# A change to a kernel

A Trainium2 kernel in raw Bass. Each change is traced through the code before it is run; then its result is given, and at the end why.

## The inputs

From the reference program:

~~~python
kernel_name = 'mk_macaron_d2_jaxref_r8_d88f5c'
~~~

The reference program's inputs, by name, type and shape:

~~~text
L0_attn_x: float32 [1, 1024, 256]
L0_attn_in_proj_w: float32 [10272, 256]
L0_attn_conv_w: float32 [6144, 1, 4]
L0_attn_conv_b: float32 [6144]
L0_attn_dt_bias: float32 [32]
L0_attn_A_log: float32 [32]
L0_attn_D: float32 [32]
L0_attn_norm_w: float32 [4096]
L0_attn_out_proj_w: float32 [256, 4096]
L0_ffn_Wr: float32 [256, 1]
L0_ffn_br: float32 [1]
L0_ffn_W1: float32 [256, 1024]
L0_ffn_b1: float32 [1024]
L0_ffn_W2: float32 [1024, 256]
L0_ffn_b2: float32 [256]
L1_attn_wq: float32 [256, 16, 128]
L1_attn_wk: float32 [256, 16, 128]
L1_attn_wv: float32 [256, 16, 128]
L1_attn_wo: float32 [16, 128, 256]
L1_ffn_in_gamma: float32 [256]
L1_ffn_in_beta: float32 [256]
L1_ffn_agg_w: float32 [256, 256]
L1_ffn_agg_b: float32 [256]
L1_ffn_pn_gamma: float32 [256]
L1_ffn_pn_beta: float32 [256]
L1_ffn_d1_w: float32 [256, 1024]
L1_ffn_d1_b: float32 [1024]
L1_ffn_d2_w: float32 [1024, 256]
L1_ffn_d2_b: float32 [256]
L1_ffn_bc_w: float32 [256, 256]
L1_ffn_bc_b: float32 [256]
L1_ffn_gate_w: float32 [256, 256]
L1_ffn_gate_b: float32 [256]
L1_ffn_out_gamma: float32 [256]
L1_ffn_out_beta: float32 [256]
~~~

## The kernel

This version passes the check below. Parts that the changes do not touch are left out, as marked.

~~~python
from contextlib import ExitStack
import concourse.bass as bass
from concourse import mybir
F32 = mybir.dt.float32
ALU = mybir.AluOpType
ACT = mybir.ActivationFunctionType
AX = mybir.AxisListType
P = 128
T = 1024
E = 256
NT = T // P
KT = E // P
TOPK = P
DFF = 1024
FT = DFF // P
HM, GM = 32, 8
CONV = 4
XTILE, BTILE, CTILE = HM, 2 * HM, 2 * HM + GM
CW = CONV + 1
# ... lines 20 to 26 stand in the diff
        open_sems = []
        def sems(phase, names):
            S = {n: nc.alloc_semaphore(phase + "_" + n) for n in names.split()}
            open_sems.extend(S.values())
            return S
        def end_phase():
            nc.clear_and_free_semaphores(list(open_sems))
            open_sems.clear()
# ... lines 35 to 37 left out
        x_sb = sb("x_sb", NT * E)
        xn_sb = sb("xn_sb", NT * E)
        xnT_sb = sb("xnT_sb", KT * T)
        X = x_sb[:, :].rearrange("p (t e) -> p t e", t=NT)
        XN = xn_sb[:, :].rearrange("p (t e) -> p t e", t=NT)
        XNT = xnT_sb[:, :].rearrange("p (k t) -> p k t", k=KT)
        ident = sb("ident", P)
        ones = sb("ones", P)
        upto = sb("upto", P)
        after = sb("after", P)
        slots = sb("slots", P)
        causal = sb("causal", P)
        ARENA = 46200
        arena = sb("arena", ARENA)
        psum = ctx.enter_context(nc.psum_tensor("psum", [P, 8 * BANK], F32))
        class Region:
            def __init__(self):
                self.at = 0
            def __call__(self, cols):
                self.at += cols
                assert self.at <= ARENA, self.at
                return arena[:, self.at - cols:self.at]
        def bank(b, n=1):
            return psum[:, b * BANK:(b + n) * BANK]
        def row(ap):
            return ap.rearrange("(a d) -> a d", a=1).to_broadcast([P, ap.shape[0]])
        def proj(pe, dst, lhs, rhs, n):
            for k in range(n):
                last = pe.matmul(dst, lhs(k), rhs(k), start=(k == 0), stop=(k == n - 1))
            return last
        def credit(g, spare, pairs):
            for i, (s, n) in enumerate(pairs):
                g.memset(spare[:, i:i + 1], 0.0).then_inc(s, n)
        LN = "stats aggr ve sd rstd xn tr xnT"
        def ln_region(take):
            return {"st": take(NT * 6).rearrange("p (t s) -> p t s", t=NT),
                    "mv": take(NT * 2).rearrange("p (t s) -> p t s", t=NT),
                    "ve": take(NT), "sd": take(NT), "rstd": take(NT)}
        def ln_dve(v, S, M, src, dst, eps, tiles=NT):
            for t in range(tiles):
                v.bn_stats(M["st"][:, t, :], src[:, t, :]).then_inc(S["stats"], 1)
            v.wait_ge(S["stats"], tiles)
            for t in range(tiles):
                v.bn_aggr(M["mv"][:, t, :], M["st"][:, t, :]).then_inc(S["aggr"], 1)
            v.wait_ge(S["aggr"], tiles)
            v.tensor_scalar(M["ve"], M["mv"][:, :, 1], eps, None, ALU.add).then_inc(S["ve"], 1)
            v.wait_ge(S["sd"], 1)
            v.reciprocal(M["rstd"], M["sd"]).then_inc(S["rstd"], 1)
            v.wait_ge(S["rstd"], 1)
            for t in range(tiles):
                v.tensor_scalar(dst[:, t, :], src[:, t, :], M["mv"][:, t, 0:1], M["rstd"][:, t:t + 1],
                                ALU.subtract, ALU.mult).then_inc(S["xn"], 1)
        def ln_sqrt(act, S, M):
            act.wait_ge(S["ve"], 1)
            nc.scalar.activation(M["sd"], M["ve"], ACT.Sqrt).then_inc(S["sd"], 1)
        def ln_pe(pe, S):
            for g in range(NT // 2):
                pe.wait_ge(S["xn"], 2 * g + 2)
                if g >= 2:
                    pe.wait_ge(S["xnT"], g - 1)
                for k in range(KT):
                    for h in range(2):
                        last = pe.transpose(bank(g % 2)[:, (2 * k + h) * P:(2 * k + h + 1) * P],
                                            XN[:, 2 * g + h, k * P:(k + 1) * P], ident[:, :])
                last.then_inc(S["tr"], 1)
        def ln_copy(act, S):
            for g in range(NT // 2):
                act.wait_ge(S["tr"], g + 1)
                nc.scalar.copy(XNT[:, :, 2 * g * P:(2 * g + 2) * P],
                               bank(g % 2).rearrange("p (k t) -> p k t", k=KT)).then_inc(S["xnT"], 1)
        def topk_ffn(name, first):
            take = Region()
            S = sems(name, LN + " w r x const wr lcol lb ltr lmax rank rk sel selT seltr selTev wexp wz zs z rz cw"
                     " g gc up hT dn ol sc res half prod")
            M = ln_region(take)
            w1 = take(KT * DFF).rearrange("p (k f) -> p k f", k=KT)
# ... lines 114 to 128 left out
            with nc.Block() as block:
                @block.sync
                def _(sp):
                    if first:
                        for t in range(NT):
                            sp.dma_start(X[:, t, :], A["x"][t * P:(t + 1) * P, :]).then_inc(S["x"], 16)
                    sp.dma_start(wr, row(A["Wr"])).then_inc(S["r"], 16)
                    sp.dma_start(br, row(A["br"])).then_inc(S["r"], 16)
                    sp.dma_start(b2, row(A["b2"])).then_inc(S["r"], 16)
                    sp.dma_start(b1, A["b1"]).then_inc(S["r"], 16)
                    sp.dma_start(w1, A["W1"].rearrange("(k p) f -> p k f", p=P)).then_inc(S["w"], 16)
                    sp.dma_start(w2, A["W2"].rearrange("(k p) e -> p k e", p=P)).then_inc(S["w"], 16)
                if first:
                    @block.gpsimd
                    def _(g):
                        g.memset(ones[:, :], 1.0).then_inc(S["const"], 1)
                        g.memset(causal[:, :], 0.0).then_inc(S["const"], 1)
# ... lines 146 to 157 left out
                def _(v):
# ... lines 159 to 175 left out
                    for t in range(NT):
# ... lines 177 to 182 left out
                        v.scalar_tensor_tensor(prod2[:, T:T + P], lrow[:, t * P:(t + 1) * P], lcol[:, t:t + 1],
                                               after[:, :], ALU.is_equal, ALU.mult,
                                               accum_out=parts[:, 2, t:t + 1]).then_inc(S["rank"], 1)
# ... lines 186 to 221 left out
                def _(act):
                    ln_sqrt(act, S, M)
                    act.wait_ge(S["lmax"], 1)
                    nc.scalar.activation(wexp, lcol, ACT.Exp, bias=nmax[:, 0:1]).then_inc(S["wexp"], 1)
                    for f in range(FT):
                        act.wait_ge(S["up"], f + 1)
                        nc.scalar.activation(hT[:, f, :], bank(2 + f % 2)[:, 0:TOPK], ACT.Gelu,
                                             bias=b1[:, f:f + 1]).then_inc(S["hT"], 1)
# ... lines 230 to 265 left out
        def mamba():
# ... lines 267 to 274 left out
            spare = take(32)
# ... lines 276 to 280 left out
            common = take.at
# ... lines 282 to 298 left out
            def conv_newest(act, S, b, tile, raw, at=0):
                nc.scalar.copy(raw[:, CONV - 1:], bank(at, 2)).then_inc(S["raw"], 1)
                nc.scalar.activation(xT[:, b, :], bank(at, 2), ACT.Identity, bias=tap_of(tile, CONV),
                                     scale=tap_of(tile, CONV - 1)).then_inc(S["c"], 1)
# ... lines 303 to 310 left out
            M = ln_region(take)
# ... lines 312 to 332 left out
                def _(g):
                    g.memset(raw[:, 0:CONV - 1], 0.0).then_inc(S["pad"], 1)
                    g.memset(raw2[:, 0:CONV - 1], 0.0).then_inc(S["pad"], 1)
                    credit(g, spare, [(S2["pj"], 2), (S2["c"], 2), (S2["cbp"], 2), (S2["btok"], 1), (S2["cb"], 1)]
                           + [(S3[n], 1) for n in "c st y yd ds sg u ad vr vv op oc ec".split()]
                           + [(S3[n], 2) for n in "px pg".split()])
# ... lines 339 to 399 left out
            with nc.Block() as block:
                @block.sync
                def _(sp):
                    for i in range(2):
                        sp.dma_start(wx[:, i, :, :], A["w_in"][first_tile[i]]).then_inc(S["w" + str(i)], 16)
                    with sp.Fori(0, GM) as g:
                        for i in range(2):
                            sp.wait_ge(S["pj"], g * 2 + i + 3)
                            sp.dma_start(wx[:, i, :, :], group_tile(g + 1, i)).then_inc(S["w" + str(i)], 16)
                def project(pe, g, i):
                    pe.wait_ge(S["w" + str(i)], g * 16 + 16)
                    pe.wait_ge(S["c"], g * 2 + i + 1)
                    channels(pe, wx[:, i, :, :], 2 * i).then_inc(S["pj"], 1)
# ... lines 413 to 445 left out
                def _(act):
                    for i in range(2):
                        newest(act, 0, i)
                    act.wait_ge(S["conv"], 1)
                    nc.scalar.activation(bT[:, 0, :], xT[:, 0, :], ACT.Silu).then_inc(S["xt"], 1)
                    act.wait_ge(S["conv"], 2)
                    nc.scalar.activation(CT[:, 0, :], xT[:, 1, :], ACT.Silu).then_inc(S["xt"], 1)
                    with act.Fori(0, GM // 2) as it:
                        for j in range(2):
                            g = it * 2 + j
                            for i in range(2):
                                act.wait_ge(S["xt"], g * 2 + i + 1)
                                newest(act, g + 1, i)
                            silus(act, g + 1, 1 - j)
# ... lines 460 to 481 left out
            wo = take(4 * E).rearrange("p (j e) -> p j e", j=4)
# ... lines 483 to 491 left out
            with nc.Block() as block:
                @block.sync
                def _(sp):
                    sp.dma_start(wx[:, 0, :, :], A["w_in"][XTILE]).then_inc(S["wx0"], 16)
                    sp.dma_start(cumrow[:, 0, :], cum_rows[0:1, :].to_broadcast([P, T])).then_inc(S["cr0"], 16)
                    with sp.Fori(0, PASSES) as it:
                        for j in range(OCT):
                            K, b = it * OCT + j, j % 2
                            if j % 4 == 1:
                                G = it * 2 + j // 4
# ... lines 502 to 618 left out
                def _(v):
# ... lines 620 to 627 left out
                    def normalise(G):
                        v.wait_ge(S["vr"], G + 2)
                        v.tensor_scalar(ve, bank(6)[:, 0:NT], 1.0 / (4 * P), 1e-6, ALU.mult, ALU.add).then_inc(S["vv"], 1)
                        v.wait_ge(S["sd"], G + 1)
                        v.reciprocal(rr, sd).then_inc(S["rr"], 1)
                        v.wait_ge(S["rr"], G + 1)
                        for t in range(NT):
                            v.wait_ge(S["op"], G * NT + (t + 2))
                            v.scalar_tensor_tensor(X[:, t, :], bank(7 - t % 2)[:, 0:E], rr[:, t:t + 1], X[:, t, :],
                                                   ALU.mult, ALU.add).then_inc(S["oc"], 1)
# ... lines 638 to 672 left out
        def ponder_ffn(name, last_phase):
# ... lines 674 to 677 left out
            M, MO = ln_region(take), ln_region(take)
# ... lines 679 to 694 left out
            with nc.Block() as block:
                @block.sync
                def _(sp):
# ... lines 698 to 700 left out
                    sp.dma_start(d1_b, A["d1_b"]).then_inc(S["r"], 16)
                    for dst, src in ((agg, "agg_w"), (gw, "gate_w"), (d1, "d1_w"), (d2, "d2_w"), (bcw, "bc_w")):
                        sp.dma_start(dst, A[src].rearrange("(k p) f -> p k f", p=P)).then_inc(S["w"], 16)
                    if last_phase:
                        for t in range(NT):
                            sp.wait_ge(S["fin"], t + 1)
                            sp.dma_start(out[t * P:(t + 1) * P, :], X[:, t, :]).then_inc(S["st"], 16)
                        sp.wait_ge(S["st"], 16 * NT)
                @block.gpsimd
                def _(g):
                    g.memset(mean_w, 1.0 / E).then_inc(S["pad"], 1)
                    g.memset(negmean_w, -1.0 / E).then_inc(S["pad"], 1)
                def col_ln_dve(v, src, n, gamma, beta):
                    v.wait_ge(S["m"], n + 1)
                    v.tensor_scalar(dev, src, bank(2)[:, 0:1], None, ALU.add).then_inc(S["d"], 1)
                    v.wait_ge(S["d"], n + 1)
                    v.tensor_tensor(dsq, dev, dev, ALU.mult).then_inc(S["q"], 1)
                    v.wait_ge(S["vr"], n + 1)
                    v.tensor_scalar(var, bank(3)[:, 0:1], 1e-6, None, ALU.add).then_inc(S["ve2"], 1)
                    v.wait_ge(S["sd2"], n + 1)
                    v.reciprocal(vrs, vsd).then_inc(S["rc"], 1)
                    v.wait_ge(S["rc"], n + 1)
                    v.scalar_tensor_tensor(tn, dev, vrs[:, 0:1], gamma, ALU.mult, ALU.mult).then_inc(S["n"], 1)
                    v.wait_ge(S["n"], n + 1)
                    v.tensor_tensor(tt, tn, beta, ALU.add).then_inc(S["t"], 1)
# ... lines 726 to 728 left out
                def col_ln_pe(pe, src, n):
                    proj(pe, bank(2)[:, 0:1], lambda k: negmean_w, lambda k: src[:, k:k + 1], KT).then_inc(S["m"], 1)
                    pe.wait_ge(S["q"], n + 1)
                    proj(pe, bank(3)[:, 0:1], lambda k: mean_w, lambda k: dsq[:, k:k + 1], KT).then_inc(S["vr"], 1)
                newest = XNT[:, :, T - 1]
                @block.tensor
                def _(pe):
                    ln_pe(pe, S)
                    pe.wait_ge(S["xnT"], NT // 2)
# ... lines 738 to 740 left out
                    def gates(g):
                        if g >= 2:
                            pe.wait_ge(S["gs"], g - 1)
                        for h in range(2):
                            t = 2 * g + h
                            last = proj(pe, bank(6 + g % 2)[:, h * E:(h + 1) * E],
                                        lambda k: XNT[:, k, t * P:(t + 1) * P], lambda k: gw[:, k, :], KT)
# ... lines 748 to 751 left out
                    for m in range(KT):
                        last = proj(pe, bank(4)[:, m:m + 1], lambda k: agg[:, k, m * P:(m + 1) * P],
                                    lambda k: tt[:, k:k + 1], KT)
                    last.then_inc(S["ap"], 1)
                    with pe.Fori(0, 4) as i:
# ... lines 757 to 759 left out
                        for f in range(FT):
                            last = proj(pe, bank(5)[:, f:f + 1], lambda k: d1[:, k, f * P:(f + 1) * P],
                                        lambda k: tt[:, k:k + 1], KT)
                        last.then_inc(S["up"], 1)
                        pe.wait_ge(S["h"], i + 1)
                        for m in range(KT):
                            last = proj(pe, bank(4)[:, m:m + 1], lambda k: d2[:, k, m * P:(m + 1) * P],
# ... lines 767 to 769 left out
                    proj(pe, bank(3)[:, 0:E], lambda k: th[:, k:k + 1].to_broadcast([P, P]), lambda k: bcw[:, k, :],
                         KT).then_inc(S["bc"], 1)
                @block.scalar
                def _(act):
                    ln_sqrt(act, S, M)
                    ln_copy(act, S)
                    col_ln_act(act, 0)
                    act.wait_ge(S["gs"], NT // 2)
                    nc.scalar.activation(SG, SG, ACT.Sigmoid).then_inc(S["sg"], 1)
                    with act.Fori(0, 4) as i:
                        col_ln_act(act, i + 1)
                        act.wait_ge(S["hb"], i + 1)
                        nc.scalar.activation(hh, hb, ACT.Gelu).then_inc(S["h"], 1)
                    ln_sqrt(act, SO, MO)
                @block.vector
                def _(v):
                    ln_dve(v, S, M, X, XN, 1e-5)
                    v.wait_ge(S["r"], 16 * 6)
                    col_ln_dve(v, newest, 0, in_g, in_b)
                    for g in range(NT // 2):
                        v.wait_ge(S["gp"], g + 1)
                        v.tensor_tensor(SG[:, 2 * g:2 * g + 2, :], bank(6 + g % 2).rearrange("p (t e) -> p t e", t=2),
                                        gb.unsqueeze(1).to_broadcast([P, 2, E]), ALU.add).then_inc(S["gs"], 1)
                    v.wait_ge(S["ap"], 1)
                    v.tensor_tensor(th, bank(4)[:, 0:KT], agg_b, ALU.add).then_inc(S["th"], 1)
                    v.wait_ge(S["th"], 1)
                    with v.Fori(0, 4) as i:
                        v.tensor_tensor(th2, th, d2_b, ALU.add).then_inc(S["b1"], 1)
                        col_ln_dve(v, th, i + 1, pn_g, pn_b)
                        v.wait_ge(S["up"], i + 1)
                        v.tensor_tensor(hb, bank(5)[:, 0:FT], d1_b, ALU.add).then_inc(S["hb"], 1)
                        v.wait_ge(S["dn"], i + 1)
                        v.wait_ge(S["b1"], i + 1)
                        v.tensor_tensor(th, bank(4)[:, 0:KT], th2, ALU.add).then_inc(S["th"], 1)
                        v.wait_ge(S["th"], i + 2)
                    v.wait_ge(S["bc"], 1)
                    v.tensor_tensor(bcrow, bank(3)[:, 0:E], bcb, ALU.add).then_inc(S["bcr"], 1)
                    v.wait_ge(S["bcr"], 1)
                    v.wait_ge(S["sg"], 1)
                    v.tensor_tensor(SG, SG, wide(bcrow), ALU.mult).then_inc(S["mul"], 1)
                    v.wait_ge(S["mul"], 1)
                    v.tensor_tensor(SG, SG, XN, ALU.add).then_inc(S["out"], 1)
                    v.wait_ge(S["out"], 1)
                    ln_dve(v, SO, MO, SG, SG, 1e-6)
                    v.wait_ge(SO["xn"], NT)
                    v.tensor_tensor(SG, SG, wide(out_g), ALU.mult).then_inc(S["og"], 1)
                    v.wait_ge(S["og"], 1)
                    v.tensor_tensor(SG, SG, wide(out_b), ALU.add).then_inc(S["ob"], 1)
                    v.wait_ge(S["ob"], 1)
                    for t in range(NT):
                        v.scalar_tensor_tensor(X[:, t, :], SG[:, t, :], 0.5, X[:, t, :], ALU.mult,
# ... lines 821 to 1076 stand in the diff
        end_phase()
        topk_ffn("fb", False)
        end_phase()
        ponder_ffn("pa", False)
        end_phase()
        attention()
        end_phase()
        ponder_ffn("pb", True)
def kernel(**inputs):
    import numpy as np
    import concourse.bacc as bacc
    from concourse.bass_utils import run_bass_kernel_spmd
    def f(name):
        return np.ascontiguousarray(inputs[name])
    def columns(name):
# ... lines 1092 to 1104 stand in the diff
        "W2": f("L0_ffn_W2"), "b2": f("L0_ffn_b2"),
        "w_in": np.concatenate([tiles, tiles[:1]]), "w_dt": w_in[-HM:].T,
# ... lines 1107 to 1114 stand in the diff
        "d1_b": columns("L1_ffn_d1_b"), "gate_b": f("L1_ffn_gate_b"), "bc_b": f("L1_ffn_bc_b"),
        "out_g": f("L1_ffn_out_gamma"), "out_b": f("L1_ffn_out_beta"),
        "agg_w": f("L1_ffn_agg_w"), "gate_w": f("L1_ffn_gate_w"), "d1_w": f("L1_ffn_d1_w"), "d2_w": f("L1_ffn_d2_w"),
        "bc_w": f("L1_ffn_bc_w"),
    }
    arrays = {n: np.ascontiguousarray(a) for n, a in arrays.items()}
    nc = bacc.Bacc("TRN2", target_bir_lowering=False, num_devices=1)
    A = {n: nc.dram_tensor("in_" + n, a.shape, mybir.dt.from_np(a.dtype), kind="ExternalInput").ap()
         for n, a in arrays.items()}
    A["cum_rows"] = nc.dram_tensor("cum_rows", ((HM + 1) * NT, P), F32, kind="Internal").ap()
    out = nc.dram_tensor("out_x", (T, E), F32, kind="ExternalOutput").ap()
    build(nc, A, out)
    r = run_bass_kernel_spmd(nc, [{"in_" + n: a for n, a in arrays.items()}], core_ids=[0])
    return r.results[0]["out_x"].reshape(1, T, E)
~~~

## The check

Each version is built for the chip and then run in the instruction-level simulator with its race detector on. The run must end, and the outputs must be finite and agree with the reference within bounds. A version can fail by a data race, a semaphore race, a deadlock, NaN or inf, wrong values, a read of memory that it has not written, or a refusal by the build. The simulator fills memory that was never written with NaN and refuses most reads of bytes that still belong to an earlier tile.

## Change 1, to the kernel above

~~~diff
--- before.py
+++ after.py
@@ -20,7 +20,6 @@
 NH = 16
 HALF = T // 2
 BANK = 512
-ATTN_SCALE = 1.0 / 128.0
 NEG = -1e30
 def build(nc, A, out):
     with ExitStack() as ctx:
@@ -821,256 +820,257 @@
                                                ALU.add).then_inc(S["fin"], 1)
         def attention():
             take = Region()
-            V = take(NH * NT * P).rearrange("p (t n) -> p t n", t=NT)
+            S = sems("ah", LN + " w0 w1 wo tab pq t1 t2 rd vp vc sc msk mx ex rcp no tr2 ta tw tv pv oe op oa")
+            M = ln_region(take)
+            spare = take(16)
             OT = take(NH * T).rearrange("p (h t) -> p h t", h=NH)
-            common = take.at
-            S = sems("av", LN + " w vp vc")
-            SA = sems("ah", "w0 w1 tab pq t1 t2 rd sc msk mx nb ex rcp tr tev pv oe")
-            SW = sems("ao", "w p a")
-            M = ln_region(take)
-            wv = take(KT * NH * P).rearrange("p (k n) -> p k n", k=KT)
-            spare = take(8)
-            NB = NH * P // BANK
+            wo = take(NH * E).rearrange("p (h e) -> p h e", h=NH)
+            cos_t, sin_t = take(T), take(T)
+            wqkv = take(6 * E).rearrange("p (b u k d) -> p b u k d", b=2, u=3, k=KT)
+            qk = take(4 * T).rearrange("p (b u t) -> p b u t", b=2, u=2)
+            V = take(2 * T).rearrange("p (b t d) -> p b t d", b=2, t=NT)
+            turn = take(2 * HALF).rearrange("p (b t) -> p b t", b=2)
+            pr = take(2 * T).rearrange("p (b t) -> p b t", b=2)
+            PT = take(2 * T).rearrange("p (b t) -> p b t", b=2)
+            nmx, rsum, rinv = take(2), take(2), take(2)
+            NU = 4
+            FOUR = BANK // P
+            LATE = NT - FOUR
+            HALFP = P // 2
+            w_o = A["wo"].rearrange("(h p) e -> p h e", p=P)
             with nc.Block() as block:
                 @block.sync
                 def _(sp):
-                    sp.dma_start(wv, A["wv"].rearrange("(k p) n -> p k n", p=P)).then_inc(S["w"], 16)
-                @block.gpsimd
-                def _(g):
-                    credit(g, spare, [(SA[s], n) for s, n in (("pq", 1), ("t2", 2), ("rd", 2), ("ex", 2), ("tr", 1), ("tev", 1), ("pv", 2), ("oe", 2))])
-                @block.vector
-                def _(v):
-                    ln_dve(v, S, M, X, XN, 1e-5)
+                    sp.dma_start(wqkv[:, 0, :, :, :], A["w_qkv"][0]).then_inc(S["w0"], 16)
+                    sp.dma_start(cos_t, A["cos"]).then_inc(S["tab"], 16)
+                    sp.dma_start(sin_t, A["sin"]).then_inc(S["tab"], 16)
+                    sp.dma_start(wqkv[:, 1, :, :, :], A["w_qkv"][1]).then_inc(S["w1"], 16)
+                    with sp.Fori(0, NH // 2 - 1) as it:
+                        for j in range(2):
+                            h = it * 2 + j
+                            sp.wait_ge(S["vp"], (h + 1) * NU)
+                            sp.dma_start(wqkv[:, j, :, :, :], A["w_qkv"][bass.ds(h + 2, 1)]
+                                         .rearrange("o p u k d -> p (o u) k d")).then_inc(S["w" + str(j)], 16)
+                            if j == 0:
+                                sp.dma_start(wo[:, bass.ds(h, 2), :], w_o[:, bass.ds(h, 2), :]).then_inc(S["wo"], 16)
+                    sp.dma_start(wo[:, NH - 2:, :], w_o[:, NH - 2:, :]).then_inc(S["wo"], 16)
+                def project(pe, f, b, u, loads):
+                    if u == 0:
+                        pe.wait_ge(S["w" + str(b)], loads * 16)
+                    pe.wait_ge(S["t2"], f * NU + (u + 1))
+                    if u < 2 and not (isinstance(f, int) and f == 0):
+                        pe.wait_ge(S["tv"], f * FOUR + (u - 3))
+                    proj(pe, bank(u % 2), lambda k: wqkv[:, b, u // 2, k, :],
+                         lambda k: XNT[:, k, u % 2 * HALF:(u % 2 + 1) * HALF], KT).then_inc(S["pq"], 1)
+                def project_v(pe, f, b, u):
+                    pe.wait_ge(S["vc"], f * NU + (u + 1))
+                    for t in range(2):
+                        last = proj(pe, bank(7)[:, (2 + t) * P:(3 + t) * P],
+                                    lambda k: XNT[:, k, (2 * u + t) * P:(2 * u + t + 1) * P],
+                                    lambda k: wqkv[:, b, 2, k, :], KT)
+                    last.then_inc(S["vp"], 1)
+                def heads(engine, first, step, last):
+                    first()
+                    with engine.Fori(0, NH // 2 - 1) as it:
+                        for j in range(2):
+                            for i in range(1, NT):
+                                step(it * 2 + j, j, i, True, None)
+                            step(it * 2 + (j + 1), 1 - j, 0, True, it + 2)
+                    for j in range(2):
+                        for i in range(1, NT):
+                            step(NH - 2 + j, j, i, j == 0, None)
+                        if j == 0:
+                            step(NH - 1, 1, 0, False, None)
+                    last()
+                @block.tensor
+                def _(pe):
+                    def scores(h, j, i):
+                        n = h * NT + i
+                        if i == 0:
+                            pe.wait_ge(S["rd"], (h + 1) * NU + 2)
+                        pe.wait_ge(S["ex"], n + 1)
+                        for lo in range(0, (i + 1) * P, BANK):
+                            hi = min(lo + BANK, (i + 1) * P)
+                            last = pe.matmul(bank(2 + i % 2 * 2, 2)[:, lo:hi], qk[:, j, 0, i * P:(i + 1) * P],
+                                             qk[:, j, 1, lo:hi], start=True, stop=True)
+                        last.then_inc(S["sc"], 1)
+                    def transposed(h, i, rotations):
+                        n = h * NT + i
+                        pe.wait_ge(S["no"], n + 1)
+                        pe.wait_ge(S["ta"], n + 1)
+                        for c in range(0, min(FOUR, i + 1)):
+                            last = pe.transpose(bank(6)[:, c * P:(c + 1) * P], pr[:, i % 2, c * P:(c + 1) * P],
+                                                ident[:, :])
+                        last.then_inc(S["tr2"], 1)
+                        if i >= LATE:
+                            if i < LATE + 2:
+                                pe.wait_ge(S["t2"], rotations)
+                            pe.wait_ge(S["tv"], h * FOUR + (i - LATE + 1))
+                            for c in range(FOUR, i + 1):
+                                last = pe.transpose(bank(i % 2)[:, (c - FOUR) * P:(c - FOUR + 1) * P],
+                                                    pr[:, i % 2, c * P:(c + 1) * P], ident[:, :])
+                            last.then_inc(S["tw"], 1)
+                    def outputs(h, j, i):
+                        if i == 0:
+                            pe.wait_ge(S["vc"], (h + 1) * NU + 1)
+                        n = h * NT + i
+                        pe.wait_ge(S["oe"], n + 1)
+                        pe.wait_ge(S["ta"], n + 2)
+                        for c in range(i + 1):
+                            if c == FOUR:
+                                pe.wait_ge(S["tv"], h * FOUR + (i - LATE + 3))
+                            last = pe.matmul(bank(7)[:, 0:P], V[:, j, c, :],
+                                             PT[:, i % 2, c * P:(c + 1) * P], start=(c == 0), stop=(c == i))
+                        last.then_inc(S["pv"], 1)
+                    def step(h, j, i, more, loads):
+                        if i + 1 < NT:
+                            scores(h, j, i + 1)
+                        elif more:
+                            scores(h + 1, 1 - j, 0)
+                        if more and i < NU:
+                            project(pe, h + 1, 1 - j, i, loads)
+                        if i:
+                            outputs(h, j, i - 1)
+                        elif not (isinstance(h, int) and h == 0):
+                            outputs(h - 1, 1 - j, NT - 1)
+                        if more and i < NU:
+                            project_v(pe, h + 1, 1 - j, i)
+                        transposed(h, i, (h + 2 if more else h + 1) * NU + 2)
+                    def first():
+                        ln_pe(pe, S)
+                        pe.wait_ge(S["xnT"], NT // 2)
+                        for u in range(NU):
+                            project(pe, 0, 0, u, 1)
+                        for u in range(NU):
+                            project_v(pe, 0, 0, u)
+                        scores(0, 0, 0)
+                        step(0, 0, 0, True, 1)
+                    def last_step():
+                        outputs(NH - 1, 1, NT - 1)
+                        pe.wait_ge(S["wo"], NH // 2 * 16)
+                        pe.wait_ge(S["oe"], NH * NT + 1)
+                        for t in range(NT):
+                            if t >= 2:
+                                pe.wait_ge(S["oa"], t - 1)
+                            proj(pe, bank(2 + t % 2)[:, 0:E], lambda h: OT[:, h, t * P:(t + 1) * P],
+                                 lambda h: wo[:, h, :], NH).then_inc(S["op"], 1)
+                    heads(pe, first, step, last_step)
                 @block.scalar
                 def _(act):
-                    ln_sqrt(act, S, M)
-                    ln_copy(act, S)
-                    for n in range(NT * NB):
-                        act.wait_ge(S["vp"], n + 1)
-                        nc.scalar.copy(V[:, n // NB, n % NB * BANK:(n % NB + 1) * BANK], bank(4 + n % 4)).then_inc(S["vc"], 1)
-                @block.tensor
-                def _(pe):
-                    ln_pe(pe, S)
-                    pe.wait_ge(S["xnT"], NT // 2)
-                    pe.wait_ge(S["w"], 16)
-                    for n in range(NT * NB):
-                        if n >= 4:
-                            pe.wait_ge(S["vc"], n - 3)
-                        t = n // NB
-                        proj(pe, bank(4 + n % 4), lambda k: XNT[:, k, t * P:(t + 1) * P],
-                             lambda k: wv[:, k, n % NB * BANK:(n % NB + 1) * BANK], KT).then_inc(S["vp"], 1)
-            take.at = common
-            S = SA
-            cos_t, sin_t = take(T), take(T)
-            wqk = take(4 * E).rearrange("p (b u k d) -> p b u k d", b=2, u=2, k=KT)
-            qk = take(4 * T).rearrange("p (b u t) -> p b u t", b=2, u=2)
-            turn = take(2 * HALF).rearrange("p (b t) -> p b t", b=2)
-            pr = take(2 * T).rearrange("p (b t) -> p b t", b=2)
-            PT = take(2 * T).rearrange("p (b t) -> p b t", b=2)
-            oS = take(T)
-            nmx, nb, rsum, rinv = take(2), take(2), take(2), take(2)
-            NU = 4
-            TG = 14
-            groups, outs, m = {}, {}, 0
-            for i in range(NT):
-                groups[i] = [(m, 0, min(4, i + 1))]
-                m += 1
-                if i == 5:
-                    outs[i] = (m, 0)
-                    m += 1
-                if i >= 4:
-                    groups[i].append((m, 4, i + 1))
-                    m += 1
-            outs[NT] = (m, 4)
-            m += 1
-            assert m == TG
-            HALFP = P // 2
-            with nc.Block() as block:
-                @block.sync
-                def _(sp):
-                    sp.dma_start(wqk[:, 0, :, :, :], A["w_qk"][0]).then_inc(S["w0"], 16)
-                    sp.dma_start(cos_t, A["cos"]).then_inc(S["tab"], 16)
-                    sp.dma_start(sin_t, A["sin"]).then_inc(S["tab"], 16)
-                    with sp.Fori(0, NH // 2) as it:
-                        for j in range(2):
-                            h = it * 2 + j
-                            sp.wait_ge(S["pq"], h * NU + 1)
-                            sp.dma_start(wqk[:, 1 - j, :, :, :], A["w_qk"][bass.ds(h + 1, 1)]
-                                         .rearrange("o p u k d -> p (o u) k d")).then_inc(S["w" + str(1 - j)], 16)
-                def project(pe, f, b, u):
-                    r = f * NU + u
-                    pe.wait_ge(S["t2"], r + 1)
-                    proj(pe, bank(u % 2), lambda k: wqk[:, b, u // 2, k, :],
-                         lambda k: XNT[:, k, u % 2 * HALF:(u % 2 + 1) * HALF], KT).then_inc(S["pq"], 1)
-                @block.tensor
-                def _(pe):
-                    pe.wait_ge(S["w0"], 16)
-                    for u in range(NU):
-                        project(pe, 0, 0, u)
-                    with pe.Fori(0, NH // 2) as it:
-                        for j in range(2):
-                            h = it * 2 + j
-                            def scores(i):
-                                n = h * NT + i
-                                pe.wait_ge(S["ex"], n + 1)
-                                base = 2 + i % 2 * 2
-                                for lo in range(0, (i + 1) * P, BANK):
-                                    hi = min(lo + BANK, (i + 1) * P)
-                                    last = pe.matmul(bank(base, 2)[:, lo:hi], qk[:, j, 0, i * P:(i + 1) * P],
-                                                     qk[:, j, 1, lo:hi], start=True, stop=True)
-                                last.then_inc(S["sc"], 1)
-                            def transposed(i, q):
-                                n = h * NT + i
-                                m, lo, hi = groups[i][q]
-                                pe.wait_ge(S["ex"], n + 3)
-                                pe.wait_ge(S["tev"], h * TG + (m + 1))
-                                for c in range(lo, hi):
-                                    last = pe.transpose(bank(6)[:, (c - lo) * P:(c - lo + 1) * P],
-                                                        pr[:, i % 2, c * P:(c + 1) * P], ident[:, :])
-                                last.then_inc(S["tr"], 1)
-                            def outputs(i, q):
-                                n = h * NT + i
-                                m, lo, hi = groups[i][q]
-                                if q == 0:
-                                    pe.wait_ge(S["oe"], n + 2)
-                                pe.wait_ge(S["tev"], h * TG + (m + 2))
-                                for c in range(lo, hi):
-                                    last = pe.matmul(bank(7)[:, 0:P], PT[:, i % 2, c * P:(c + 1) * P],
-                                                     V[:, c, bass.ds(h * P, P)], start=(c == 0), stop=(c == i))
-                                if hi == i + 1:
-                                    last.then_inc(S["pv"], 1)
-                            def turned_outputs(m, lo):
-                                pe.wait_ge(S["oe"], h * NT + (lo + 6))
-                                pe.wait_ge(S["tev"], h * TG + (m + 1))
-                                for c in range(lo, lo + 4):
-                                    last = pe.transpose(bank(6)[:, (c - lo) * P:(c - lo + 1) * P],
-                                                        oS[:, c * P:(c + 1) * P], ident[:, :])
-                                last.then_inc(S["tr"], 1)
-                            pe.wait_ge(S["rd"], (h + 1) * NU + 2)
-                            scores(0)
-                            pe.wait_ge(S["w" + str(1 - j)], (it + 1 if j == 0 else it + 2) * 16)
-                            for i in range(NT):
-                                if i + 1 < NT:
-                                    scores(i + 1)
-                                if i < NU:
-                                    project(pe, h + 1, 1 - j, i)
-                                if i:
-                                    outputs(i - 1, 0)
-                                transposed(i, 0)
-                                if i and len(groups[i - 1]) > 1:
-                                    outputs(i - 1, 1)
-                                if i in outs:
-                                    turned_outputs(*outs[i])
-                                if len(groups[i]) > 1:
-                                    transposed(i, 1)
-                            for q in range(2):
-                                outputs(NT - 1, q)
-                            turned_outputs(*outs[NT])
-                @block.scalar
-                def _(act):
-                    with act.Fori(0, NH // 2) as it:
-                        for j in range(2):
-                            h = it * 2 + j
-                            def out_tile(i):
-                                act.wait_ge(S["pv"], h * NT + (i + 3))
-                                act.wait_ge(S["rcp"], h * NT + (i + 1))
-                                nc.scalar.activation(oS[:, i * P:(i + 1) * P], bank(7)[:, 0:P], ACT.Copy,
-                                                     scale=rinv[:, i % 2:i % 2 + 1]).then_inc(S["oe"], 1)
-                            def out_rows(m, lo):
-                                act.wait_ge(S["tr"], h * TG + (m + 2))
-                                nc.scalar.copy(OT[:, bass.ds(h, 1), lo * P:(lo + 4) * P]
-                                               .rearrange("p o t -> p (o t)"), bank(6)).then_inc(S["tev"], 1)
-                            def turned(i, q):
-                                m, lo, hi = groups[i][q]
-                                act.wait_ge(S["tr"], h * TG + (m + 2))
-                                nc.scalar.copy(PT[:, i % 2, lo * P:hi * P], bank(6)[:, 0:(hi - lo) * P])\
-                                  .then_inc(S["tev"], 1)
-                            for i in range(NT):
-                                n, b = h * NT + i, i % 2
-                                act.wait_ge(S["nb"], n + 1)
-                                nc.scalar.activation(pr[:, b, 0:(i + 1) * P], bank(2 + 2 * b, 2)[:, 0:(i + 1) * P],
-                                                     ACT.Exp, bias=nb[:, b:b + 1], scale=ATTN_SCALE,
-                                                     accum_out=rsum[:, b:b + 1]).then_inc(S["ex"], 1)
-                                turned(i, 0)
-                                if i:
-                                    out_tile(i - 1)
-                                if i in outs:
-                                    out_rows(*outs[i])
-                                if len(groups[i]) > 1:
-                                    turned(i, 1)
-                            out_tile(NT - 1)
-                            out_rows(*outs[NT])
+                    def exponentials(h, i):
+                        n, b = h * NT + i, i % 2
+                        act.wait_ge(S["mx"], n + 1)
+                        act.wait_ge(S["tr2"], n + 1)
+                        if i >= LATE + 2 or i < 2:
+                            act.wait_ge(S["tw"], h * FOUR + (i - LATE + 1 if i >= 2 else i + 1))
+                        nc.scalar.activation(pr[:, b, 0:(i + 1) * P], bank(2 + 2 * b, 2)[:, 0:(i + 1) * P],
+                                             ACT.Exp, bias=nmx[:, b:b + 1], accum_out=rsum[:, b:b + 1])\
+                          .then_inc(S["ex"], 1)
+                    def turned(h, i):
+                        n = h * NT + i
+                        act.wait_ge(S["tr2"], n + 3)
+                        act.wait_ge(S["pv"], n + 1)
+                        w = min(FOUR, i + 1) * P
+                        nc.scalar.copy(PT[:, i % 2, 0:w], bank(6)[:, 0:w]).then_inc(S["ta"], 1)
+                    def output(h, i):
+                        act.wait_ge(S["pv"], h * NT + (i + 3))
+                        nc.scalar.copy(OT[:, bass.ds(h, 1), i * P:(i + 1) * P].rearrange("p o t -> p (o t)"),
+                                       bank(7)[:, 0:P]).then_inc(S["oe"], 1)
+                    def values(f, b, u):
+                        act.wait_ge(S["vp"], f * NU + (u + 1))
+                        nc.scalar.copy(V[:, b, 2 * u:2 * u + 2, :],
+                                       bank(7)[:, 2 * P:4 * P].rearrange("p (t d) -> p t d", t=2)).then_inc(S["vc"], 1)
+                    def step(h, j, i, more, loads):
+                        if i + 1 < NT:
+                            exponentials(h, i + 1)
+                        elif more:
+                            exponentials(h + 1, 0)
+                        if i:
+                            output(h, i - 1)
+                        elif not (isinstance(h, int) and h == 0):
+                            output(h - 1, NT - 1)
+                        if more and i < NU:
+                            values(h + 1, 1 - j, i)
+                        turned(h, i)
+                    def first():
+                        ln_sqrt(act, S, M)
+                        ln_copy(act, S)
+                        for u in range(NU):
+                            values(0, 0, u)
+                        exponentials(0, 0)
+                        step(0, 0, 0, True, 1)
+                    heads(act, first, step, lambda: output(NH - 1, NT - 1))
                 @block.gpsimd
                 def _(g):
                     def add(f, b, u):
-                        r = f * NU + u
-                        g.wait_ge(S["t2"], r + 3)
+                        g.wait_ge(S["t2"], f * NU + (u + 3))
                         dst = qk[:, b, u // 2, u % 2 * HALF:(u % 2 + 1) * HALF]
                         g.tensor_tensor(dst, dst, turn[:, u % 2, :], ALU.add).then_inc(S["rd"], 1)
-                    for u in range(NU):
-                        add(0, 0, u)
-                    with g.Fori(0, NH // 2) as it:
-                        for j in range(2):
-                            for u in range(NU):
-                                add(it * 2 + j + 1, 1 - j, u)
+                    def step(h, j, i, more, loads):
+                        if more and i < NU:
+                            add(h + 1, 1 - j, i)
+                    def first():
+                        credit(g, spare, [(S[s], n) for s, n in (("t2", 2), ("rd", 2), ("vc", 1), ("ex", 2), ("tr2", 2),
+                                                                 ("ta", 1), ("tw", 2), ("tv", 2), ("pv", 2), ("oe", 1))])
+                        for u in range(NU):
+                            add(0, 0, u)
+                        step(0, 0, 0, True, 1)
+                    heads(g, first, step, lambda: None)
                 @block.vector
                 def _(v):
                     def rotate(f, b, u):
                         r = f * NU + u
                         cols_ = slice(u % 2 * HALF, (u % 2 + 1) * HALF)
-                        v.wait_ge(S["pq"], r + 2)
+                        v.wait_ge(S["pq"], r + 1)
                         v.tensor_tensor(qk[:, b, u // 2, cols_], bank(u % 2), cos_t[:, cols_], ALU.mult).then_inc(S["t1"], 1)
                         v.wait_ge(S["rd"], r + 1)
                         v.tensor_tensor(turn[0:HALFP, u % 2, :], bank(u % 2)[HALFP:P, :], sin_t[HALFP:P, cols_],
                                         ALU.mult).then_inc(S["t1"], 1)
                         v.tensor_tensor(turn[HALFP:P, u % 2, :], bank(u % 2)[0:HALFP, :], sin_t[0:HALFP, cols_],
                                         ALU.mult).then_inc(S["t2"], 1)
-                    v.wait_ge(S["tab"], 32)
-                    for u in range(NU):
-                        rotate(0, 0, u)
-                    with v.Fori(0, NH // 2) as it:
-                        for j in range(2):
-                            h = it * 2 + j
-                            for i in range(NT):
-                                n = h * NT + i
-                                b = i % 2
-                                s = bank(2 + 2 * b, 2)
-                                v.wait_ge(S["sc"], n + 1)
-                                v.tensor_tensor(s[:, i * P:(i + 1) * P], s[:, i * P:(i + 1) * P], causal[:, :],
-                                                ALU.add).then_inc(S["msk"], 1)
-                                v.wait_ge(S["msk"], n + 1)
-                                v.tensor_reduce(nmx[:, b:b + 1], s[:, 0:(i + 1) * P], AX.X, ALU.max,
-                                                negate=True).then_inc(S["mx"], 1)
-                                v.wait_ge(S["mx"], n + 1)
-                                v.tensor_scalar(nb[:, b:b + 1], nmx[:, b:b + 1], ATTN_SCALE, None,
-                                                ALU.mult).then_inc(S["nb"], 1)
-                                if i < NU:
-                                    rotate(h + 1, 1 - j, i)
-                                for q in ([i - 1] if i else []) + ([i] if i == NT - 1 else []):
-                                    v.wait_ge(S["ex"], h * NT + (q + 3))
-                                    v.wait_ge(S["oe"], h * NT + (q + 1))
-                                    v.reciprocal(rinv[:, q % 2:q % 2 + 1], rsum[:, q % 2:q % 2 + 1])\
-                                     .then_inc(S["rcp"], 1)
-            take.at = common
-            wo = take(NH * E).rearrange("p (h e) -> p h e", h=NH)
-            S = SW
-            with nc.Block() as block:
-                @block.sync
-                def _(sp):
-                    sp.dma_start(wo, A["wo"].rearrange("(h p) e -> p h e", p=P)).then_inc(S["w"], 16)
-                @block.tensor
-                def _(pe):
-                    pe.wait_ge(S["w"], 16)
-                    for t in range(NT):
-                        if t >= 2:
-                            pe.wait_ge(S["a"], t - 1)
-                        proj(pe, bank(t % 2)[:, 0:E], lambda h: OT[:, h, t * P:(t + 1) * P], lambda h: wo[:, h, :],
-                             NH).then_inc(S["p"], 1)
-                @block.vector
-                def _(v):
-                    for t in range(NT):
-                        v.wait_ge(S["p"], t + 1)
-                        v.tensor_tensor(X[:, t, :], X[:, t, :], bank(t % 2)[:, 0:E], ALU.add).then_inc(S["a"], 1)
+                    def maximum(h, i):
+                        n, b = h * NT + i, i % 2
+                        s = bank(2 + 2 * b, 2)
+                        v.wait_ge(S["sc"], n + 1)
+                        v.tensor_tensor(s[:, i * P:(i + 1) * P], s[:, i * P:(i + 1) * P], causal[:, :],
+                                        ALU.add).then_inc(S["msk"], 1)
+                        v.wait_ge(S["msk"], n + 1)
+                        v.tensor_reduce(nmx[:, b:b + 1], s[:, 0:(i + 1) * P], AX.X, ALU.max,
+                                        negate=True).then_inc(S["mx"], 1)
+                    def normalise(h, i):
+                        n, b = h * NT + i, i % 2
+                        v.wait_ge(S["ex"], n + 3)
+                        v.reciprocal(rinv[:, b:b + 1], rsum[:, b:b + 1]).then_inc(S["rcp"], 1)
+                        v.wait_ge(S["rcp"], n + 1)
+                        v.tensor_scalar(pr[:, b, 0:(i + 1) * P], pr[:, b, 0:(i + 1) * P], rinv[:, b:b + 1], None,
+                                        ALU.mult).then_inc(S["no"], 1)
+                    def turned(h, i):
+                        v.wait_ge(S["tw"], h * FOUR + (i - LATE + 3))
+                        v.wait_ge(S["pv"], h * NT + (i + 1))
+                        w = (i + 1 - FOUR) * P
+                        v.tensor_copy(PT[:, i % 2, FOUR * P:(i + 1) * P], bank(i % 2)[:, 0:w]).then_inc(S["tv"], 1)
+                    def step(h, j, i, more, loads):
+                        normalise(h, i)
+                        if i + 1 < NT:
+                            maximum(h, i + 1)
+                        elif more:
+                            maximum(h + 1, 0)
+                        if more and i < NU:
+                            rotate(h + 1, 1 - j, i)
+                        if i >= LATE:
+                            turned(h, i)
+                    def first():
+                        ln_dve(v, S, M, X, XN, 1e-5)
+                        v.wait_ge(S["tab"], 32)
+                        for u in range(NU):
+                            rotate(0, 0, u)
+                        maximum(0, 0)
+                        step(0, 0, 0, True, 1)
+                    def last_step():
+                        for t in range(NT):
+                            v.wait_ge(S["op"], t + 1)
+                            v.tensor_tensor(X[:, t, :], X[:, t, :], bank(2 + t % 2)[:, 0:E], ALU.add).then_inc(S["oa"], 1)
+                    heads(v, first, step, last_step)
         topk_ffn("fa", True)
         end_phase()
         mamba()
@@ -1092,13 +1092,13 @@
         return f(name).reshape(-1, P).T
     w_in = f("L0_attn_in_proj_w")
     tiles = w_in[:-HM].reshape(-1, P, KT, P).transpose(0, 3, 2, 1)
-    wq, wk = (f(n).reshape(KT, P, NH, P).transpose(2, 1, 0, 3) for n in ("L1_attn_wq", "L1_attn_wk"))
-    w_qk = np.stack([wq, wk], axis=2)
+    w_qkv = np.stack([f("L1_attn_" + n).reshape(KT, P, NH, P).transpose(2, 1, 0, 3) for n in ("wq", "wk", "wv")], axis=2)
     conv = np.concatenate([f("L0_attn_conv_w")[:, 0, :], f("L0_attn_conv_b")[:, None]], axis=1)
     half = P // 2
     freqs = np.power(np.float32(10000.0), -np.arange(half, dtype=np.float32) / np.float32(half))
     rad = (np.arange(T, dtype=np.float32)[:, None] * freqs[None, :]).astype(np.float32).T
-    cos, sin = np.cos(rad).astype(np.float32), np.sin(rad).astype(np.float32)
+    mult = np.sqrt(np.float32(1.0 / 128.0))
+    cos, sin = np.cos(rad).astype(np.float32) * mult, np.sin(rad).astype(np.float32) * mult
     arrays = {
         "x": f("L0_attn_x").reshape(T, E),
         "Wr": f("L0_ffn_Wr").reshape(E), "br": f("L0_ffn_br"), "W1": f("L0_ffn_W1"), "b1": columns("L0_ffn_b1"),
@@ -1107,8 +1107,7 @@
         "conv": np.concatenate([conv, conv[:P]]),
         "dt_bias": f("L0_attn_dt_bias"), "A_log": f("L0_attn_A_log"), "D": f("L0_attn_D"),
         "norm_w": columns("L0_attn_norm_w"), "w_out": f("L0_attn_out_proj_w").T,
-        "w_qk": np.concatenate([w_qk, w_qk[:1]]),
-        "wv": f("L1_attn_wv").reshape(E, NH * P), "wo": f("L1_attn_wo").reshape(NH * P, E),
+        "w_qkv": w_qkv, "wo": f("L1_attn_wo").reshape(NH * P, E),
         "cos": np.concatenate([cos, cos]), "sin": np.concatenate([sin, -sin]),
         "cols": np.stack([columns(n) for n in ("L1_ffn_in_gamma", "L1_ffn_in_beta", "L1_ffn_agg_b", "L1_ffn_pn_gamma",
                                                "L1_ffn_pn_beta", "L1_ffn_d2_b")], axis=1),
~~~

### Trace

1. The hunks, in order.
   - `ATTN_SCALE` is removed.
   - `attention()` becomes one Block with one semaphore set "ah". It has new arena tiles (`wo`, `wqkv`, a double-buffered `V`) and new helpers on all five engines.
   - PSUM use: banks 0/1 for q/k projections and late transposes, 2 to 5 for scores, 6 for early transposes, 7 for outputs (columns 0:128) and V projections (columns 256:512).
   - On the host, `w_qkv` is stacked from three weights, cos and sin are multiplied by sqrt(1/128), and `wv`/`w_qk` leave `arrays`.

2. Space in columns: LN 88, spare 16, OT 16384, wo 4096, tables 2048, wqkv 1536, qk 4096, V 2048, turn 1024, pr 2048, PT 2048, small 6. That sums to 35438, below 46200. `credit` uses 10 of the 16 spare columns.

3. Host values. Each weight becomes (16,128,2,128), and the stack on axis 2 gives (16,128,3,2,128), which matches `[p,u,k,d]`. Both q and k carry sqrt(1/128), so the score carries 1/128. `bias=nmx` is therefore the right shift without a scale.

4. Weight loads. Could a reload overwrite a head still in use? The load of head h+2 into buffer j waits `vp >= (h+1)*4`, the last V projection of head h. That projection follows the head's q/k matmuls on TensorE, where matmuls complete in program order. For it=6, j=1 the load is head 15, and `project` waits buffer 1 for `loads*16` = 8*16, which is one initial load plus seven. `wo` gets 7+1 loads, and the wait is 128. Counts agree.

5. Credits. Could an engine's increment meet a wait meant for a credit? `transposed` increments `tr2` after `ta >= 1`, and the `ta` credit follows that of `tr2` on GpSimd. `turned` on VectorE needs `pv >= 5`, behind the credits. Values need `vp`, which needs `vc >= 1`. `rotate` waits `rd >= 1`, credited after `t2`. The first exponential waits `tw >= 1`, later than the `ex` credit. No ambiguous wait appears.

6. Banks 0/1. Head f=1, u=0 waits `t2 >= 5`: 2 credits plus rotations 0 to 2, so bank 0 was read. Its `tv >= 1` is a credit. For f=2, u=0 the wait is `tv >= 5`, which is 2 plus turns i=4,5,6 of head 0; that covers bank 0's last reader. Late transposes at i=4,5 wait for all rotations of the next head: for h=0, `t2 >= 10` = 2+8. At i=6, `tv >= 3` covers i=4. Each is closed at whole-bank width.

7. Scores, `pr` and `rsum`. `scores` n waits `ex >= n+1`, so exponential n-2 is done with the banks and `nmx`. Exponential n waits `tr2 >= n+1`, so early transposes of n-2 are done. For i=6, `tw >= 4h+3` covers late i=4; for i=0 of head 1, `tw >= 5` covers i=6 of head 0. `normalise` waits `ex >= n+3` and `rcp >= n+1`, and the transposes wait `no >= n+1`. The reciprocal of n overwrites `rinv` only after `tr2`, which followed `no` of n-2.

8. `PT` and bank 6. ACT's copy waits `tr2 >= n+3` and `pv >= n+1`, so outputs n-2 are done. The next transposes wait `ta >= n+1`, the copy of n-1. `outputs` at c=4 waits `tv >= 4h+i-1`, exactly the late copy of tile i. V as stationary and PT as moving give [d, query], the layout OT needs.

9. Deadlock. In step i, PE issues scores i+1, project, outputs i-1, V projection, transposes i. VectorE normalises i from an exponential of the previous step, then takes maximum i+1 from the scores just issued. ACT then takes exponential i+1, output i-1, values and copy i. At the head turn, `scores(h+1, 0)` needs additions finished around step 3. No cycle is found.

10. Bank 7, first direction. Can `outputs(h, i-1)` write while ACT still runs `values` of step i-1? It waits `ta >= n+2` for n = 8h+i-1. That is the copy `turned(h, i-1)`, issued on ACT after those values on a strict FIFO, and ACT's completions are counted through `ta`. This direction has an ordering chain.

11. Bank 7, other direction. After `outputs(h, i-1)` increments `pv`, the next PE work is `project_v(pe, h + 1, 1 - j, i)`. Its only wait is `S["vc"], f * NU + (u + 1)`. At h=0, i=1 this is f=1, u=1, `vc >= 6`: credit 1, four values of head 0, and values(1,0) from step 0. That is already implied by the `ta` wait of step 10. Meanwhile ACT's `output(0, 0)` waits `pv >= 3` and copies `bank(7)[:, 0:P]` on all 128 partitions. Does anything hold the V matmuls until `oe` rises? The next `oe` wait is in `outputs(0, 1)`, a step later, and `vc` of the current step rises after the output copy, too late to serve. So PE writes `bank(7)[:, 2 * P:4 * P]` with nothing ordering it against ACT's read of columns 0:128.

12. Do disjoint columns close that? The Trainium skill's PSUM page says they do not: a TensorE write and a ScalarE read of one bank in the same 32-partition quadrant collide even at disjoint columns, with an error raised and reader data damaged. The bytes differ, so a detector that compares bytes only would stay silent. The pattern recurs at i=1 to 3 of head 0, then i=0 to 3 of heads 1 to 14.

13. Accumulation flags in bank 7. `start=True` of a V group clears bits of the whole bank, but the outputs group has already ended in PE order and its data stays. No partial sum is lost.

14. The tail: `oe >= 129` is 1+128, after all outputs. Banks 2/3 alternate under `oa >= t-1`, and `V` buffers are refilled only after the output copy of the head before last. Nothing open.

15. Weighing. Space, counts, values and slot reuse agree on every traced trip. The one unordered pair is the V projection's write against the output copy's read in bank 7. The two are released by the same `pv` increment, so overlap is likely on ordinary timing. The forecast is a PSUM bank conflict, with real doubt whether the detector judges by bank or by bytes; if by bytes, the version would be expected to pass.

Verdict before the run: it fails with a data race (chance of passing: 45 in 100).

### Result

The version failed with a data race.

~~~text
PsumBankConflict: PSUM bank conflict (core 0): Activation READ(psum) and the earlier PE WRITE(psum) both use PSUM bank 7, partitions 0-31, and nothing orders them: the earlier instruction is PE instruction #2150 and engine Activation is only synchronized with PE instructions through #2146.
Prior Instruction I-4793 :  PE Matmult out=[dt.float32@psum_set+3968:[[4096, 128], [1, 128]]] in=[dt.float32@arena_set+24040:[[46200, 128], [1, 128]], dt.float32@xnT_sb_set+1408:[[2048, 128], [1, 128]]] start_tensor_calc=False stop_tensor_calc=True tile_size=(128, 128) tile_position=(0, 0)  update:S[ah_vp]++1
Current Instruction I-5686 : ACT TensorCopy out=[dt.float32@arena_set:R[Activation_tmp_5693][[46200, 128], [1, 128]]] in=[dt.float32@psum_set+3584:[[4096, 128], [1, 128]]]  update:S[ah_oe]++1
~~~

## Trying a fix

Step 11 found this fault. PE #2150, updating `ah_vp`, writes psum column 3968 (bank 7, column 384); the Activation copy updating `ah_oe` reads from 3584, column 0. `project_v` must wait until `oe` counts the preceding output copy: `f * NT + (u + 1 - NT)`, credit included.

~~~diff
--- before.py
+++ after.py
@@ -865,4 +865,6 @@
                 def project_v(pe, f, b, u):
                     pe.wait_ge(S["vc"], f * NU + (u + 1))
+                    if not (isinstance(f, int) and f == 0):
+                        pe.wait_ge(S["oe"], f * NT + (u + 1 - NT))
                     for t in range(2):
                         last = proj(pe, bank(7)[:, (2 + t) * P:(3 + t) * P],
~~~

At f = h + 1, u = i the wait is `oe >= 8h + i + 1`, one credit plus outputs 0 to 8h + i - 1, so the copy of `outputs(h, i-1)` has ended. That copy precedes `values` and `turned` on ACT, and its exponential needs only scores already issued, so no cycle appears. Head 0's own projections need no such wait. A recount of banks 0 to 6 shows every pair ordered; a hidden second fault or a wrong value remains the risk. Chance of passing: 86 in 100.

The patched version passed the check.

The run confirms the patch: the conflict is gone and the outputs agree. The patched version was not run on a chip. It cures the fault, giving up the overlap of a head's V matmuls with the preceding output copy. No other place needs it. In the forecast, "needs only scores already issued" is false: `exponentials` also waits on `mx`, `tr2` and, for four values of `i`, `tw`, all supplied without this V projection.

## Why change 1 failed

The deciding rule is in the Trainium skill's PSUM page: two engines must be ordered per bank and quadrant, even at disjoint columns. By that page an overlap on a chip raises `PSUM_COLLISION` and damages the read data, so a chip is exposed to harm too (not run).

Before the change, V was projected in a Block of its own, ahead of the heads. During the heads bank 7 held outputs alone, and their matmuls waited on `oe`.

The trace in hindsight. The forecast was right. Steps 11 and 12 decided it.

Step 15 is false in "released by the same `pv` increment". `project_v` has no `pv` wait; it waits on `vc` and follows `outputs` in PE's queue, while only ACT's copy waits on `pv`. Step 1 is also false in "new helpers on all five engines": the sync block defines and calls no helper, and `heads` runs on the other four. Nor is `wo` a new arena tile, as step 1 lists it: the code before already takes it with the same line, and the change only moves it. The forecast does not need any of these statements.

The result settles the doubt of steps 12 and 15: between two engines in PSUM the detector judges by bank and quadrant, not by bytes. Recounted and sound are the 35438 columns, `vc >= 6`, `t2 >= 10`, `tw >= 5`, `oe >= 129` and the eight loads of buffer 1. The patched version passed with only the `oe` wait added, so no second fault was hidden behind the first.

To carry over. When a merge puts a second matmul result into other columns of a PSUM bank that another engine still drains in the same 32-partition quadrant, check that something orders the new matmul after that drain: a wait on the drain, or on work that the draining engine completes after it. A wait on the new result's own earlier copies does not order it when those copies come before the drain.
